# A change to a kernel

A Trainium2 kernel in Tile. Each change is traced through the code before it is run; then its result is given, and at the end why.

## The inputs

The reference program's inputs, by name, type and shape:

~~~text
x: float32 [8, 512, 256]
ctx_1024: float32 [8, 64, 256]
mask_Bx1x1xS2_ff0: float32 [8, 1, 1, 64]
L0_xattn_wq: float32 [256, 256]
L0_xattn_bq: float32 [256]
L0_xattn_wk: float32 [256, 256]
L0_xattn_bk: float32 [256]
L0_xattn_wv: float32 [256, 256]
L0_xattn_bv: float32 [256]
L0_xattn_wo: float32 [256, 256]
L0_xattn_bo: float32 [256]
L0_ffn_w_router: float32 [256]
L0_ffn_w_block: float32 [256, 256]
L1_xattn_Wq: float32 [256, 256]
L1_xattn_bq: float32 [256]
L1_xattn_Wk: float32 [256, 256]
L1_xattn_bk: float32 [256]
L1_xattn_Wv: float32 [256, 256]
L1_xattn_bv: float32 [256]
L1_xattn_Wo: float32 [256, 256]
L1_xattn_bo: float32 [256]
L1_ffn_gate_w: float32 [8, 256]
L1_ffn_gate_up_proj: float32 [8, 2048, 256]
L1_ffn_down_proj: float32 [8, 256, 1024]
~~~

## The kernel

This version passes the check below.

~~~python
from contextlib import ExitStack
import concourse.bass as bass
import concourse.tile as tile
from concourse import mybir
from concourse.masks import make_identity
from concourse._compat import with_exitstack
F32 = mybir.dt.float32
AF = mybir.ActivationFunctionType
ALU = mybir.AluOpType
AX = mybir.AxisListType
PSUM = bass.MemoryType.PSUM
P = 128
B = 8
S = 512
SK = 64
D = 256
H = 16
DK = 16
NC = D // P
HC = H // NC
TB = S // P
NT = B * TB
KEEP = 384
E = 8
TOPK = 2
FF = 1024
NF = FF // P
EPS = 1e-5
VW = 2 * (DK + 1)
@with_exitstack
def xattn_ffn_kernel(ctx: ExitStack, tc: tile.TileContext, a: dict, out: bass.AP):
    nc = tc.nc
    keep = ctx.enter_context(tc.tile_pool(name="keep", bufs=1))
    x_sb = keep.tile([P, NT, D], F32, name="x_sb")
    xnT4 = keep.tile([P, NC, NT * P], F32, name="xnT4")
    comb = keep.tile([P, NT, E], F32, name="comb")
    wpool = ctx.enter_context(tc.tile_pool(name="wpool", bufs=1))
    x_t = a["x"].rearrange("b (t p) d -> b p t d", p=P)
    def load_expert(pool, e):
        wgu = pool.tile([P, NC, 2 * FF], F32, tag="wgu", name=f"wgu_{e}")
        wdn = pool.tile([P, NF, D], F32, tag="wdn", name=f"wdn_{e}")
        for c in range(NC):
            nc.sync.dma_start(wgu[:, c, :], a["guT"][e, c * P : (c + 1) * P, :])
        nc.sync.dma_start(wdn, a["dnT"][e].rearrange("(f p) d -> p f d", p=P))
        return wgu, wdn
    with ExitStack() as front:
        const = front.enter_context(tc.tile_pool(name="const", bufs=1))
        work = front.enter_context(tc.tile_pool(name="work", bufs=2))
        small = front.enter_context(tc.tile_pool(name="small", bufs=4))
        ps_m = front.enter_context(tc.tile_pool(name="ps_m", bufs=3, space=PSUM))
        ps_s = front.enter_context(tc.tile_pool(name="ps_s", bufs=2, space=PSUM))
        ps_t = front.enter_context(tc.tile_pool(name="ps_t", bufs=3, space=PSUM))
        def load_mat(name):
            w = const.tile([P, NC, D], F32, name=f"w_{name}")
            nc.gpsimd.dma_start(w, a[name].rearrange("(c p) o -> p c o", p=P))
            return w
        def load_col(name):
            v = const.tile([P, NC], F32, name=f"c_{name}")
            nc.gpsimd.dma_start(v, a[name])
            return v
        def load_row(name):
            v = const.tile([P, D], F32, name=f"r_{name}")
            nc.gpsimd.dma_start(v, a[name].partition_broadcast(P))
            return v
        ctxT = const.tile([P, NC, B, 2, SK], F32, name="ctxT")
        nc.sync.dma_start(x_sb[:, 0:TB, :], x_t[0])
        for r in range(2):
            for c in range(NC):
                nc.sync.dma_start(
                    ctxT[:, c, :, r, :],
                    a["ctxT"][c * P : (c + 1) * P, :].rearrange("p (b k) -> p b k", b=B),
                )
        layers = []
        for l in range(2):
            layers.append(
                {
                    **{n: load_mat(f"{n}{l}") for n in ("wk", "wv", "wq", "wo")},
                    **{n: load_col(f"{n}{l}") for n in ("bk", "bq")},
                    **{n: load_row(f"{n}{l}") for n in ("bv", "bo")},
                }
            )
        for b in range(1, B):
            nc.sync.dma_start(x_sb[:, b * TB : (b + 1) * TB, :], x_t[b])
        w_block = load_mat("w_block")
        w_router = load_col("w_router")
        gwT = const.tile([P, NC, E], F32, name="gwT")
        nc.gpsimd.dma_start(gwT, a["gwT"].rearrange("(c p) e -> p c e", p=P))
        maskb = const.tile([P, B, SK], F32, name="maskb")
        nc.gpsimd.dma_start(
            maskb.rearrange("p b k -> p (b k)"), a["mask"].partition_broadcast(P)
        )
        first_expert = load_expert(wpool, 0)
        ident = const.tile([P, P], F32, name="ident")
        make_identity(nc, ident)
        headm = const.tile([P, HC], F32, name="headm")
        nc.gpsimd.memset(headm, 1.0)
        nc.gpsimd.affine_select(
            out=headm, in_=headm, compare_op=ALU.is_ge, fill=0.0,
            base=0, pattern=[[-DK, HC]], channel_multiplier=1,
        )
        nc.gpsimd.affine_select(
            out=headm, in_=headm, compare_op=ALU.is_ge, fill=0.0,
            base=DK - 1, pattern=[[DK, HC]], channel_multiplier=-1,
        )
        before = const.tile([P, S], F32, name="before")
        nc.gpsimd.memset(before, 1.0)
        nc.gpsimd.affine_select(
            out=before, in_=before, compare_op=ALU.is_gt, fill=0.0,
            base=S - P, pattern=[[-1, S]], channel_multiplier=1,
        )
        lower = const.tile([P, E, E], F32, name="lower")
        nc.gpsimd.memset(lower, 1.0)
        nc.gpsimd.affine_select(
            out=lower, in_=lower, compare_op=ALU.is_gt, fill=0.0,
            base=0, pattern=[[1, E], [-1, E]], channel_multiplier=0,
        )
        mhalf = const.tile([P, TB], F32, name="mhalf")
        nc.gpsimd.memset(mhalf, -0.5)
        wr_b = const.tile([P, NC, P], F32, name="wr_b")
        for c in range(NC):
            nc.vector.tensor_copy(wr_b[:, c, :], w_router[:, c : c + 1].to_broadcast([P, P]))
        nc.vector.tensor_scalar_mul(maskb, maskb, -1000000000.0)
        def keys_values(l, w):
            nc.vector.tensor_scalar_mul(w["bq"], w["bq"], 0.25)
            kT = const.tile([P, NC, B, SK], F32, name=f"kT_{l}")
            for c in range(NC):
                ps = ps_m.tile([P, B, SK], F32, tag="m", name=f"ps_k_{l}_{c}")
                for k in range(NC):
                    nc.tensor.matmul(
                        ps,
                        lhsT=w["wk"][:, k, c * P : (c + 1) * P],
                        rhs=ctxT[:, k, :, 0, :],
                        start=(k == 0),
                        stop=(k == NC - 1),
                    )
                nc.vector.tensor_scalar_add(kT[:, c], ps, w["bk"][:, c : c + 1])
            vbd = const.tile([P, B, H // 2, VW], F32, name=f"vbd_{l}")
            nc.gpsimd.memset(vbd, 0.0)
            for r in range(2):
                o = r * (DK + 1)
                nc.gpsimd.memset(vbd[r * SK : (r + 1) * SK, :, :, o + DK : o + DK + 1], 1.0)
            bv = w["bv"].rearrange("p (j r d) -> p j r d", r=2, d=DK)
            for b in range(B):
                ps = ps_m.tile([P, H // 2, 2, DK], F32, tag="m", name=f"ps_v_{l}_{b}")
                for k in range(NC):
                    nc.tensor.matmul(
                        ps.rearrange("p j r d -> p (j r d)"),
                        lhsT=ctxT[:, k, b, :, :].rearrange("p r k -> p (r k)"),
                        rhs=w["wv"][:, k, :],
                        start=(k == 0),
                        stop=(k == NC - 1),
                    )
                for r in range(2):
                    rows, o = slice(r * SK, (r + 1) * SK), r * (DK + 1)
                    nc.vector.tensor_tensor(
                        vbd[rows, b, :, o : o + DK], ps[rows, :, r, :], bv[rows, :, r, :], ALU.add
                    )
            w["kT"], w["vbd"] = kT, vbd
        def layernorm(b, ph):
            mv = small.tile([P, TB, nc.vector.BN_AGGR_DIM], F32, tag="mv", name=f"mv_{ph}_{b}")
            for t in range(TB):
                st = small.tile([P, nc.vector.BN_STATS_DIM], F32, tag="st", name=f"st_{ph}_{b}_{t}")
                nc.vector.bn_stats(st, x_sb[:, b * TB + t, :])
                nc.vector.bn_aggr(mv[:, t, :], st)
            ve = small.tile([P, TB], F32, tag="ve", name=f"ve_{ph}_{b}")
            nc.vector.tensor_scalar_add(ve, mv[:, :, 1], EPS)
            rstd = small.tile([P, TB], F32, tag="rstd", name=f"rstd_{ph}_{b}")
            nc.gpsimd.tensor_tensor(rstd, ve, mhalf, ALU.pow)
            xn = work.tile([P, TB, D], F32, tag="xn", name=f"xn_{ph}_{b}")
            for t in range(TB):
                nc.vector.tensor_scalar(
                    xn[:, t, :],
                    x_sb[:, b * TB + t, :],
                    mv[:, t, 0:1],
                    rstd[:, t : t + 1],
                    ALU.subtract,
                    ALU.mult,
                )
            return xn
        def transposed(xn, dst, b, ph):
            for c in range(NC):
                ps = ps_t.tile([P, S], F32, tag="t", name=f"ps_x_{ph}_{b}_{c}")
                for t in range(TB):
                    nc.tensor.transpose(
                        ps[:, t * P : (t + 1) * P], xn[:, t, c * P : (c + 1) * P], ident
                    )
                nc.scalar.copy(dst[:, c, :], ps)
        def attention_in(b, ph, w):
            xn = layernorm(b, ph)
            for t in range(TB):
                nc.gpsimd.tensor_tensor(
                    x_sb[:, b * TB + t, :], x_sb[:, b * TB + t, :], w["bo"], ALU.add
                )
            xT = work.tile([P, NC, S], F32, tag="xT", name=f"xT_{ph}_{b}")
            transposed(xn, xT, b, ph)
            qT = work.tile([P, NC, S], F32, tag="qT", name=f"qT_{ph}_{b}")
            for c in range(NC):
                ps = ps_m.tile([P, S], F32, tag="m", name=f"ps_q_{ph}_{b}_{c}")
                for k in range(NC):
                    nc.tensor.matmul(
                        ps,
                        lhsT=w["wq"][:, k, c * P : (c + 1) * P],
                        rhs=xT[:, k, :],
                        start=(k == 0),
                        stop=(k == NC - 1),
                    )
                nc.scalar.activation(
                    qT[:, c, :], ps, AF.Identity, bias=w["bq"][:, c : c + 1], scale=0.25
                )
            kbd = work.tile([P, NC, HC, SK], F32, tag="kbd", name=f"kbd_{ph}_{b}")
            for c in range(NC):
                nc.vector.tensor_tensor(
                    kbd[:, c],
                    w["kT"][:, c, b, :].unsqueeze(1).to_broadcast([P, HC, SK]),
                    headm.unsqueeze(2).to_broadcast([P, HC, SK]),
                    ALU.mult,
                )
            return qT, kbd
        def attention_tile(b, t, ph, w, qT, kbd, masked):
            n = f"{ph}_{b}_{t}"
            rows = slice(t * P, (t + 1) * P)
            cx = work.tile([P, NC, HC // 2, 2, DK], F32, tag="cx", name=f"cx_{n}")
            for c in range(NC):
                sc = ps_s.tile([P, HC, SK], F32, tag="s", name=f"sc_{n}_{c}")
                nc.tensor.matmul(
                    sc.rearrange("p h k -> p (h k)"),
                    lhsT=qT[:, c, rows],
                    rhs=kbd[:, c].rearrange("p h k -> p (h k)"),
                    start=True,
                    stop=True,
                )
                ex = work.tile([P, HC, SK], F32, tag="ex", name=f"ex_{n}_{c}", bufs=3)
                src = sc
                if masked:
                    nc.vector.tensor_tensor(
                        ex, sc, maskb[:, b, :].unsqueeze(1).to_broadcast([P, HC, SK]), ALU.add
                    )
                    src = ex
                mx = small.tile([P, HC], F32, tag="mx", name=f"mx_{n}_{c}")
                nc.vector.tensor_reduce(mx, src, AX.X, ALU.max)
                nc.vector.tensor_tensor(
                    ex, src, mx.unsqueeze(2).to_broadcast([P, HC, SK]), ALU.subtract
                )
                nc.scalar.activation(ex, ex, AF.Exp)
                pt = ps_t.tile([P, HC // 2, P], F32, tag="t", name=f"pt_{n}_{c}")
                for j in range(HC // 2):
                    nc.tensor.transpose(
                        pt[:, j, :],
                        ex[:, 2 * j : 2 * j + 2, :].rearrange("p h k -> p (h k)"),
                        ident,
                    )
                pT = work.tile([P, HC // 2, P], F32, tag="pT", name=f"pT_{n}_{c}")
                nc.scalar.copy(pT, pt)
                po = ps_m.tile([P, HC // 2, 2, DK + 1], F32, tag="m", name=f"po_{n}_{c}")
                for j in range(HC // 2):
                    nc.tensor.matmul(
                        po[:, j].rearrange("p r d -> p (r d)"),
                        lhsT=pT[:, j, :],
                        rhs=w["vbd"][:, b, c * (HC // 2) + j, :],
                        start=True,
                        stop=True,
                    )
                rs = small.tile([P, HC // 2, 2, 1], F32, tag="rs", name=f"rs_{n}_{c}")
                nc.vector.reciprocal(rs, po[:, :, :, DK : DK + 1])
                nc.vector.tensor_tensor(
                    cx[:, c],
                    po[:, :, :, 0:DK],
                    rs.to_broadcast([P, HC // 2, 2, DK]),
                    ALU.mult,
                )
            ct = ps_t.tile([P, NC, P], F32, tag="t", name=f"ct_{n}")
            for c in range(NC):
                nc.tensor.transpose(ct[:, c, :], cx[:, c].rearrange("p j r d -> p (j r d)"), ident)
            cT = work.tile([P, NC, P], F32, tag="cT", name=f"cT_{n}")
            nc.scalar.copy(cT, ct)
            py = ps_m.tile([P, D], F32, tag="m", name=f"py_{n}")
            for c in range(NC):
                nc.tensor.matmul(
                    py, lhsT=cT[:, c, :], rhs=w["wo"][:, c, :], start=(c == 0), stop=(c == NC - 1)
                )
            nc.vector.tensor_tensor(x_sb[:, b * TB + t, :], py, x_sb[:, b * TB + t, :], ALU.add)
        def attention(ph, w, masked):
            ready = attention_in(0, ph, w)
            for b in range(B):
                qT, kbd = ready
                if b + 1 < B:
                    ready = attention_in(b + 1, ph, w)
                for t in range(TB):
                    attention_tile(b, t, ph, w, qT, kbd, masked)
        keys_values(0, layers[0])
        attention(0, layers[0], False)
        keys_values(1, layers[1])
        for b in range(B):
            xn = layernorm(b, 1)
            xT = work.tile([P, NC, S], F32, tag="xT", name=f"xT_1_{b}")
            transposed(xn, xT, b, 1)
            ps = ps_s.tile([P, S], F32, tag="s", name=f"ps_r_{b}")
            for c in range(NC):
                nc.tensor.matmul(
                    ps, lhsT=wr_b[:, c, :], rhs=xT[:, c, :], start=(c == 0), stop=(c == NC - 1)
                )
            srow = work.tile([P, TB, P], F32, tag="qT", name=f"srow_{b}")
            nc.scalar.copy(srow.rearrange("p t q -> p (t q)"), ps)
            junk = work.tile([P, TB, P], F32, tag="kbd", name=f"junk_{b}")
            nc.vector.tensor_tensor(
                junk, srow, ident.unsqueeze(1).to_broadcast([P, TB, P]), ALU.mult
            )
            scol = small.tile([P, TB], F32, tag="scol", name=f"scol_{b}")
            nc.vector.tensor_reduce(scol, junk, AX.X, ALU.add)
            more = small.tile([P, TB], F32, tag="more", name=f"more_{b}")
            ties = small.tile([P, TB], F32, tag="ties", name=f"ties_{b}")
            sflat = srow.rearrange("p t q -> p (t q)")
            jflat = junk.rearrange("p t q -> p (t q)")
            for t in range(TB):
                nc.vector.tensor_scalar(
                    jflat, sflat, scol[:, t : t + 1], None, ALU.is_gt, ALU.add,
                    accum_out=more[:, t : t + 1],
                )
                nc.vector.scalar_tensor_tensor(
                    jflat[:, : (t + 1) * P],
                    sflat[:, : (t + 1) * P],
                    scol[:, t : t + 1],
                    before[:, S - (t + 1) * P :],
                    ALU.is_equal,
                    ALU.mult,
                    accum_out=ties[:, t : t + 1],
                )
            nc.vector.tensor_tensor(more, more, ties, ALU.add)
            sel = small.tile([P, TB], F32, tag="sel", name=f"sel_{b}")
            nsel = small.tile([P, TB], F32, tag="nsel", name=f"nsel_{b}")
            nc.vector.tensor_scalar(sel, more, float(KEEP), None, ALU.is_lt)
            nc.vector.tensor_scalar(nsel, more, float(KEEP), None, ALU.is_ge)
            for t in range(TB):
                py = ps_m.tile([P, D], F32, tag="m", name=f"pf_{b}_{t}")
                for c in range(NC):
                    nc.tensor.matmul(
                        py,
                        lhsT=xT[:, c, t * P : (t + 1) * P],
                        rhs=w_block[:, c, :],
                        start=(c == 0),
                        stop=(c == NC - 1),
                    )
                ge = work.tile([P, D], F32, tag="cx", name=f"ge_{b}_{t}")
                nc.scalar.activation(ge, py, AF.Gelu_apprx_tanh)
                xt = x_sb[:, b * TB + t, :]
                nc.vector.scalar_tensor_tensor(
                    ge, ge, sel[:, t : t + 1], xt, ALU.mult, ALU.add
                )
                nc.vector.scalar_tensor_tensor(
                    xt, xn[:, t, :], nsel[:, t : t + 1], ge, ALU.mult, ALU.add
                )
        attention(2, layers[1], True)
        lg = const.tile([P, NT, E], F32, name="lg")
        for b in range(B):
            xn = layernorm(b, 3)
            transposed(xn, xnT4[:, :, b * S : (b + 1) * S], b, 3)
            ps = ps_m.tile([P, TB, E], F32, tag="m", name=f"ps_g_{b}")
            for t in range(TB):
                for c in range(NC):
                    nc.tensor.matmul(
                        ps[:, t, :],
                        lhsT=xnT4[:, c, b * S + t * P : b * S + (t + 1) * P],
                        rhs=gwT[:, c, :],
                        start=(c == 0),
                        stop=(c == NC - 1),
                    )
            nc.vector.tensor_copy(lg[:, b * TB : (b + 1) * TB, :], ps)
        hf = NT // 2
        shape = [P, hf, E, E]
        for g in range(2):
            l = lg[:, g * hf : (g + 1) * hf, :]
            mine = l.unsqueeze(3).to_broadcast(shape)
            theirs = l.unsqueeze(2).to_broadcast(shape)
            high = work.tile(shape, F32, tag="xT", name=f"high_{g}")
            tie = work.tile(shape, F32, tag="qT", name=f"tie_{g}")
            nc.vector.tensor_tensor(high, theirs, mine, ALU.is_gt)
            nc.vector.tensor_tensor(tie, theirs, mine, ALU.is_equal)
            nc.vector.tensor_tensor(tie, tie, lower.unsqueeze(1).to_broadcast(shape), ALU.mult)
            nc.vector.tensor_tensor(high, high, tie, ALU.add)
            rank = small.tile([P, hf, E], F32, tag="rank", name=f"rank_{g}", bufs=2)
            nc.vector.tensor_reduce(rank, high, AX.X, ALU.add)
            nc.vector.tensor_scalar(rank, rank, float(TOPK), None, ALU.is_lt)
            gm = small.tile([P, hf], F32, tag="gm", name=f"gm_{g}", bufs=2)
            nc.vector.tensor_reduce(gm, l, AX.X, ALU.max)
            nc.vector.tensor_tensor(
                l, l, gm.unsqueeze(2).to_broadcast([P, hf, E]), ALU.subtract
            )
            nc.scalar.activation(l, l, AF.Exp)
            nc.vector.tensor_tensor(l, l, rank, ALU.mult)
            gs = small.tile([P, hf], F32, tag="gs", name=f"gs_{g}", bufs=2)
            nc.vector.tensor_reduce(gs, l, AX.X, ALU.add)
            nc.vector.reciprocal(gs, gs)
            nc.vector.tensor_tensor(
                comb[:, g * hf : (g + 1) * hf, :],
                l,
                gs.unsqueeze(2).to_broadcast([P, hf, E]),
                ALU.mult,
            )
    wpool2 = ctx.enter_context(tc.tile_pool(name="wpool2", bufs=1))
    moe = ctx.enter_context(tc.tile_pool(name="moe", bufs=2))
    ps_gu = ctx.enter_context(tc.tile_pool(name="ps_gu", bufs=5, space=PSUM))
    ps_o = ctx.enter_context(tc.tile_pool(name="ps_o", bufs=3, space=PSUM))
    out_t = out.rearrange("b (t p) d -> b p t d", p=P)
    def gate_up(e, b, wgu):
        h = moe.tile([P, NF, S], F32, tag="h", name=f"h_{e}_{b}")
        for f in range(NF):
            pair = []
            for half in range(2):
                ps = ps_gu.tile([P, S], F32, tag="gu", name=f"gu_{e}_{b}_{f}_{half}")
                o = half * FF + f * P
                for c in range(NC):
                    nc.tensor.matmul(
                        ps,
                        lhsT=wgu[:, c, o : o + P],
                        rhs=xnT4[:, c, b * S : (b + 1) * S],
                        start=(c == 0),
                        stop=(c == NC - 1),
                    )
                pair.append(ps)
            sg = moe.tile([P, S], F32, tag="sg", name=f"sg_{e}_{b}_{f}")
            nc.scalar.activation(sg, pair[0], AF.Silu)
            nc.vector.tensor_tensor(h[:, f, :], sg, pair[1], ALU.mult)
        return h
    def down(e, b, wdn, h):
        for t in range(TB):
            ps = ps_o.tile([P, D], F32, tag="o", name=f"o_{e}_{b}_{t}")
            for f in range(NF):
                nc.tensor.matmul(
                    ps,
                    lhsT=h[:, f, t * P : (t + 1) * P],
                    rhs=wdn[:, f, :],
                    start=(f == 0),
                    stop=(f == NF - 1),
                )
            i = b * TB + t
            nc.vector.scalar_tensor_tensor(
                x_sb[:, i, :], ps, comb[:, i, e : e + 1], x_sb[:, i, :], ALU.mult, ALU.add
            )
            if e == E - 1:
                nc.sync.dma_start(out_t[b, :, t, :], x_sb[:, i, :])
    weights = first_expert
    pending = None
    for e in range(E):
        ahead = load_expert(wpool if e % 2 else wpool2, e + 1) if e + 1 < E else None
        for b in range(B):
            h = gate_up(e, b, weights[0])
            if pending is not None:
                down(*pending)
            pending = (e, b, weights[1], h)
        weights = ahead
    down(*pending)
def kernel(**inputs):
    import numpy as _np
    import concourse.bacc as _bacc
    import concourse.tile as _tile
    from concourse import mybir as _mybir
    from concourse.bass_utils import run_bass_kernel_spmd as _run
    g = {k: _np.asarray(v) for k, v in inputs.items()}
    def cols(v):
        return v.reshape(NC, P).T
    lay = {
        "x": g["x"],
        "ctxT": g["ctx_1024"].reshape(B * SK, D).T,
        "mask": g["mask_Bx1x1xS2_ff0"].reshape(B * SK),
        "w_router": cols(g["L0_ffn_w_router"]),
        "w_block": g["L0_ffn_w_block"],
        "gwT": g["L1_ffn_gate_w"].T,
        "guT": g["L1_ffn_gate_up_proj"].transpose(0, 2, 1),
        "dnT": g["L1_ffn_down_proj"].transpose(0, 2, 1),
    }
    for n in "qkvo":
        lay[f"w{n}0"] = g[f"L0_xattn_w{n}"].T
        lay[f"w{n}1"] = g[f"L1_xattn_W{n}"]
        for l in range(2):
            bias = g[f"L{l}_xattn_b{n}"]
            lay[f"b{n}{l}"] = cols(bias) if n in "qk" else bias
    nc = _bacc.Bacc("TRN2", target_bir_lowering=False, num_devices=1)
    arrays, args = {}, {}
    for name, v in lay.items():
        v = _np.ascontiguousarray(v)
        arrays[f"in_{name}_dram"] = v
        args[name] = nc.dram_tensor(
            f"in_{name}_dram", v.shape, _mybir.dt.from_np(v.dtype), kind="ExternalInput"
        ).ap()
    out = nc.dram_tensor("out_0_dram", (B, S, D), F32, kind="ExternalOutput").ap()
    with _tile.TileContext(nc) as tc:
        xattn_ffn_kernel(tc, args, out)
    r = _run(nc, [arrays], core_ids=[0])
    return r.results[0]["out_0_dram"]
~~~

## The check

Each version is built for the chip and then run in the instruction-level simulator with its race detector on. The run must end, and the outputs must be finite and agree with the reference within bounds. A version can fail by a data race, a semaphore race, a deadlock, NaN or inf, wrong values, a read of memory that it has not written, or a refusal by the build. The simulator fills memory that was never written with NaN and refuses most reads of bytes that still belong to an earlier tile. Tile gives a tile its slot at its first write; tiles of one tag take their slots in the order in which the code first writes them, while other ready work may be reordered; a deadlock over slots is found when the kernel is built.

## Change 1, to the kernel above

~~~diff
--- before.py
+++ after.py
@@ -1,10 +1,11 @@
-from contextlib import ExitStack
+from contextlib import ExitStack, nullcontext
 import concourse.bass as bass
 import concourse.tile as tile
 from concourse import mybir
 from concourse.masks import make_identity
 from concourse._compat import with_exitstack
 F32 = mybir.dt.float32
+I32 = mybir.dt.int32
 AF = mybir.ActivationFunctionType
 ALU = mybir.AluOpType
 AX = mybir.AxisListType
@@ -26,23 +27,27 @@
 FF = 1024
 NF = FF // P
 EPS = 1e-5
+QROWS = B * S
+RW = D + 4
+NFULL = 25
+NREST = 21
+BIG = 65536.0
 VW = 2 * (DK + 1)
 @with_exitstack
 def xattn_ffn_kernel(ctx: ExitStack, tc: tile.TileContext, a: dict, out: bass.AP):
     nc = tc.nc
     keep = ctx.enter_context(tc.tile_pool(name="keep", bufs=1))
     x_sb = keep.tile([P, NT, D], F32, name="x_sb")
-    xnT4 = keep.tile([P, NC, NT * P], F32, name="xnT4")
-    comb = keep.tile([P, NT, E], F32, name="comb")
-    wpool = ctx.enter_context(tc.tile_pool(name="wpool", bufs=1))
+    ident = keep.tile([P, P], F32, name="ident")
+    make_identity(nc, ident)
+    job_e = keep.tile([P, NFULL + NREST], F32, name="job_e")
+    jobs = keep.tile([P, 2, NFULL + NREST], I32, name="jobs")
+    pad = keep.tile([P, NREST], I32, name="pad")
+    wpool = ctx.enter_context(tc.tile_pool(name="wpool", bufs=2))
+    dram = ctx.enter_context(tc.tile_pool(name="dram", bufs=1, space=bass.MemoryType.DRAM))
+    xs = dram.tile([E * QROWS + 2 * P, RW], F32, name="xs")
     x_t = a["x"].rearrange("b (t p) d -> b p t d", p=P)
-    def load_expert(pool, e):
-        wgu = pool.tile([P, NC, 2 * FF], F32, tag="wgu", name=f"wgu_{e}")
-        wdn = pool.tile([P, NF, D], F32, tag="wdn", name=f"wdn_{e}")
-        for c in range(NC):
-            nc.sync.dma_start(wgu[:, c, :], a["guT"][e, c * P : (c + 1) * P, :])
-        nc.sync.dma_start(wdn, a["dnT"][e].rearrange("(f p) d -> p f d", p=P))
-        return wgu, wdn
+    out_t = out.rearrange("b (t p) d -> b p t d", p=P)
     with ExitStack() as front:
         const = front.enter_context(tc.tile_pool(name="const", bufs=1))
         work = front.enter_context(tc.tile_pool(name="work", bufs=2))
@@ -89,9 +94,6 @@
         nc.gpsimd.dma_start(
             maskb.rearrange("p b k -> p (b k)"), a["mask"].partition_broadcast(P)
         )
-        first_expert = load_expert(wpool, 0)
-        ident = const.tile([P, P], F32, name="ident")
-        make_identity(nc, ident)
         headm = const.tile([P, HC], F32, name="headm")
         nc.gpsimd.memset(headm, 1.0)
         nc.gpsimd.affine_select(
@@ -156,7 +158,7 @@
                         vbd[rows, b, :, o : o + DK], ps[rows, :, r, :], bv[rows, :, r, :], ALU.add
                     )
             w["kT"], w["vbd"] = kT, vbd
-        def layernorm(b, ph):
+        def layernorm(b, ph, xn=None):
             mv = small.tile([P, TB, nc.vector.BN_AGGR_DIM], F32, tag="mv", name=f"mv_{ph}_{b}")
             for t in range(TB):
                 st = small.tile([P, nc.vector.BN_STATS_DIM], F32, tag="st", name=f"st_{ph}_{b}_{t}")
@@ -166,7 +168,8 @@
             nc.vector.tensor_scalar_add(ve, mv[:, :, 1], EPS)
             rstd = small.tile([P, TB], F32, tag="rstd", name=f"rstd_{ph}_{b}")
             nc.gpsimd.tensor_tensor(rstd, ve, mhalf, ALU.pow)
-            xn = work.tile([P, TB, D], F32, tag="xn", name=f"xn_{ph}_{b}")
+            if xn is None:
+                xn = work.tile([P, TB, D], F32, tag="xn", name=f"xn_{ph}_{b}")
             for t in range(TB):
                 nc.vector.tensor_scalar(
                     xn[:, t, :],
@@ -350,104 +353,347 @@
                     xt, xn[:, t, :], nsel[:, t : t + 1], ge, ALU.mult, ALU.add
                 )
         attention(2, layers[1], True)
-        lg = const.tile([P, NT, E], F32, name="lg")
-        for b in range(B):
-            xn = layernorm(b, 3)
-            transposed(xn, xnT4[:, :, b * S : (b + 1) * S], b, 3)
+        rt = front.enter_context(tc.tile_pool(name="rt", bufs=1))
+        ids = const.tile([P, NT], I32, name="ids")
+        nc.gpsimd.iota(ids, pattern=[[P, NT]], base=0, channel_multiplier=1)
+        tri = const.tile([P, P], F32, name="tri")
+        nc.gpsimd.memset(tri, 1.0)
+        nc.gpsimd.affine_select(
+            out=tri, in_=tri, compare_op=ALU.is_gt, fill=0.0,
+            base=0, pattern=[[1, P]], channel_multiplier=-1,
+        )
+        ones = const.tile([P, P], F32, name="ones")
+        nc.gpsimd.memset(ones, 1.0)
+        qbase = const.tile([P, TB, E], F32, name="qbase")
+        for e in range(E):
+            nc.gpsimd.memset(qbase[:, :, e : e + 1], float(e * QROWS))
+        eno = const.tile([P, E], F32, name="eno")
+        for e in range(E):
+            nc.gpsimd.memset(eno[:, e : e + 1], float(e))
+        seen = const.tile([P, TB + 1, E], F32, name="seen")
+        nc.vector.memset(seen[:, TB, :], 0.0)
+        def route(b):
+            for t in range(TB):
+                nc.sync.dma_start(out_t[b, :, t, :], x_sb[:, b * TB + t, :])
+            xr = rt.tile([P, TB, RW], F32, tag="xr", name=f"xr_{b}", bufs=2)
+            layernorm(b, 3, xr[:, :, 0:D])
+            xT = work.tile([P, NC, S], F32, tag="xT", name=f"xT_3_{b}")
+            transposed(xr, xT, b, 3)
             ps = ps_m.tile([P, TB, E], F32, tag="m", name=f"ps_g_{b}")
             for t in range(TB):
                 for c in range(NC):
                     nc.tensor.matmul(
                         ps[:, t, :],
-                        lhsT=xnT4[:, c, b * S + t * P : b * S + (t + 1) * P],
+                        lhsT=xT[:, c, t * P : (t + 1) * P],
                         rhs=gwT[:, c, :],
                         start=(c == 0),
                         stop=(c == NC - 1),
                     )
-            nc.vector.tensor_copy(lg[:, b * TB : (b + 1) * TB, :], ps)
-        hf = NT // 2
-        shape = [P, hf, E, E]
-        for g in range(2):
-            l = lg[:, g * hf : (g + 1) * hf, :]
+            l = rt.tile([P, TB, E], F32, tag="l", name=f"l_{b}")
+            nc.vector.tensor_copy(l, ps)
+            shape = [P, TB, E, E]
             mine = l.unsqueeze(3).to_broadcast(shape)
             theirs = l.unsqueeze(2).to_broadcast(shape)
-            high = work.tile(shape, F32, tag="xT", name=f"high_{g}")
-            tie = work.tile(shape, F32, tag="qT", name=f"tie_{g}")
+            high = rt.tile(shape, F32, tag="high", name=f"high_{b}")
+            tie = rt.tile(shape, F32, tag="tie", name=f"tie_{b}")
             nc.vector.tensor_tensor(high, theirs, mine, ALU.is_gt)
             nc.vector.tensor_tensor(tie, theirs, mine, ALU.is_equal)
             nc.vector.tensor_tensor(tie, tie, lower.unsqueeze(1).to_broadcast(shape), ALU.mult)
             nc.vector.tensor_tensor(high, high, tie, ALU.add)
-            rank = small.tile([P, hf, E], F32, tag="rank", name=f"rank_{g}", bufs=2)
-            nc.vector.tensor_reduce(rank, high, AX.X, ALU.add)
-            nc.vector.tensor_scalar(rank, rank, float(TOPK), None, ALU.is_lt)
-            gm = small.tile([P, hf], F32, tag="gm", name=f"gm_{g}", bufs=2)
+            sel = rt.tile([P, TB, E], F32, tag="sel4", name=f"sel4_{b}")
+            nc.vector.tensor_reduce(sel, high, AX.X, ALU.add)
+            nc.vector.tensor_scalar(sel, sel, float(TOPK), None, ALU.is_lt)
+            nc.vector.tensor_copy(seen[:, 0, :], seen[:, TB, :])
+            for t in range(TB):
+                nc.vector.tensor_tensor(seen[:, t + 1, :], seen[:, t, :], sel[:, t, :], ALU.add)
+            pc = ps_m.tile([P, TB, E], F32, tag="m", name=f"pc_{b}")
+            nc.tensor.matmul(pc, lhsT=tri, rhs=sel, start=True, stop=False)
+            nc.tensor.matmul(pc, lhsT=ones, rhs=seen[:, 0:TB, :], start=False, stop=True)
+            gm = rt.tile([P, TB], F32, tag="gm", name=f"gm_{b}")
             nc.vector.tensor_reduce(gm, l, AX.X, ALU.max)
             nc.vector.tensor_tensor(
-                l, l, gm.unsqueeze(2).to_broadcast([P, hf, E]), ALU.subtract
+                l, l, gm.unsqueeze(2).to_broadcast([P, TB, E]), ALU.subtract
             )
             nc.scalar.activation(l, l, AF.Exp)
-            nc.vector.tensor_tensor(l, l, rank, ALU.mult)
-            gs = small.tile([P, hf], F32, tag="gs", name=f"gs_{g}", bufs=2)
+            nc.vector.tensor_tensor(l, l, sel, ALU.mult)
+            gs = rt.tile([P, TB], F32, tag="gs", name=f"gs_{b}")
             nc.vector.tensor_reduce(gs, l, AX.X, ALU.add)
             nc.vector.reciprocal(gs, gs)
             nc.vector.tensor_tensor(
-                comb[:, g * hf : (g + 1) * hf, :],
-                l,
-                gs.unsqueeze(2).to_broadcast([P, hf, E]),
-                ALU.mult,
-            )
-    wpool2 = ctx.enter_context(tc.tile_pool(name="wpool2", bufs=1))
+                l, l, gs.unsqueeze(2).to_broadcast([P, TB, E]), ALU.mult
+            )
+            place = rt.tile([P, TB, E], F32, tag="place", name=f"place_{b}")
+            nc.vector.tensor_tensor(place, pc, qbase, ALU.add)
+            nc.vector.scalar_tensor_tensor(place, place, -BIG, sel, ALU.add, ALU.mult)
+            ends = rt.tile([P, TB, 2], F32, tag="ends", name=f"ends_{b}")
+            nc.vector.tensor_reduce(ends[:, :, 0], place, AX.X, ALU.min)
+            first = rt.tile([P, TB, E], F32, tag="first", name=f"first_{b}")
+            nc.vector.tensor_tensor(
+                first, place, ends[:, :, 0:1].to_broadcast([P, TB, E]), ALU.is_equal
+            )
+            other = rt.tile([P, TB, E], F32, tag="other", name=f"other_{b}")
+            nc.vector.tensor_tensor(other, sel, first, ALU.subtract)
+            both = rt.tile([P, TB, E], F32, tag="both", name=f"both_{b}")
+            nc.vector.tensor_tensor(both, place, other, ALU.mult)
+            nc.vector.tensor_reduce(ends[:, :, 1], both, AX.X, ALU.min)
+            slots = rt.tile([P, TB, 2], I32, tag="slots", name=f"slots_{b}")
+            nc.vector.tensor_scalar_add(slots, ends, BIG)
+            nc.vector.tensor_copy(
+                xr[:, :, D : D + 1].bitcast(I32), ids[:, b * TB : (b + 1) * TB].unsqueeze(2)
+            )
+            for mask, src, col in (
+                (first, eno.unsqueeze(1).to_broadcast([P, TB, E]), 1),
+                (first, l, 2),
+                (other, l, 3),
+            ):
+                part = rt.tile([P, TB, E], F32, tag="part", name=f"part_{b}_{col}")
+                nc.vector.tensor_tensor(part, src, mask, ALU.mult)
+                nc.vector.tensor_reduce(xr[:, :, D + col], part, AX.X, ALU.add)
+            for t in range(TB):
+                for k in range(TOPK):
+                    nc.gpsimd.indirect_dma_start(
+                        out=xs,
+                        out_offset=bass.IndirectOffsetOnAxis(ap=slots[:, t, k : k + 1], axis=0),
+                        in_=xr[:, t, :],
+                        in_offset=None,
+                    )
+        for b in range(B):
+            route(b)
+        pn = ps_m.tile([P, E], F32, tag="m", name="pn")
+        nc.tensor.matmul(pn, lhsT=ones, rhs=seen[:, TB, :], start=True, stop=True)
+        cnt = const.tile([P, E], F32, name="cnt")
+        nc.vector.tensor_copy(cnt, pn)
+        def steps(name, n, first, step):
+            v = const.tile([P, n], F32, name=name)
+            nc.gpsimd.iota(
+                v, pattern=[[step, n]], base=first, channel_multiplier=0,
+                allow_small_or_imprecise_dtypes=True,
+            )
+            return v
+        def counted(name, v, thr, n, op):
+            m = rt.tile([P, E, n], F32, tag="m_" + name, name="m_" + name)
+            nc.vector.tensor_tensor(
+                m,
+                v.unsqueeze(2).to_broadcast([P, E, n]),
+                thr.unsqueeze(1).to_broadcast([P, E, n]),
+                op,
+            )
+            r = const.tile([P, E], F32, name=name)
+            nc.vector.tensor_reduce(r, m, AX.X, ALU.add)
+            return r
+        def before_of(name, v):
+            m = rt.tile([P, E, E], F32, tag="m_before", name="m_" + name)
+            nc.vector.tensor_tensor(m, v.unsqueeze(1).to_broadcast([P, E, E]), lower, ALU.mult)
+            r = const.tile([P, E], F32, name=name)
+            nc.vector.tensor_reduce(r, m, AX.X, ALU.add)
+            return r
+        def listed(name, n, upto):
+            j = steps("j_" + name, n, 0, 1)
+            m = rt.tile([P, n, E], F32, tag="ml_" + name, name="ml_" + name)
+            c = upto.unsqueeze(1).to_broadcast([P, n, E])
+            nc.vector.tensor_tensor(m, c, j.unsqueeze(2).to_broadcast([P, n, E]), ALU.is_le)
+            ex = const.tile([P, n], F32, name="ex_" + name)
+            nc.vector.tensor_reduce(ex, m, AX.X, ALU.add)
+            nc.vector.tensor_tensor(m, m, c, ALU.mult)
+            at = const.tile([P, n], F32, name="at_" + name)
+            nc.vector.tensor_reduce(at, m, AX.X, ALU.max)
+            nc.vector.tensor_tensor(at, j, at, ALU.subtract)
+            return ex, at
+        full = counted("full", cnt, steps("thr_f", 16, 256, 256), 16, ALU.is_ge)
+        full_b = before_of("full_b", full)
+        used = const.tile([P, E], F32, name="used")
+        nc.vector.tensor_scalar(used, full_b, -1.0, float(NFULL), ALU.mult, ALU.add)
+        nc.vector.tensor_tensor(used, used, full, ALU.min)
+        nc.vector.tensor_scalar_max(used, used, 0.0)
+        left = const.tile([P, E], F32, name="left")
+        nc.vector.scalar_tensor_tensor(left, used, -256.0, cnt, ALU.mult, ALU.add)
+        nc.vector.tensor_tensor(full, full, full_b, ALU.add)
+        ex_f, at_f = listed("f", NFULL, full)
+        rest = counted("rest", left, steps("thr_r", 32, 0, 128), 32, ALU.is_gt)
+        rest_b = before_of("rest_b", rest)
+        nc.vector.tensor_tensor(rest, rest, rest_b, ALU.add)
+        ex_r, at_r = listed("r", NREST, rest)
+        own = rt.tile([P, NREST, E], F32, tag="own", name="own")
+        own2 = rt.tile([P, NREST, E], F32, tag="own2", name="own2")
+        shape = [P, NREST, E]
+        nc.vector.tensor_tensor(
+            own,
+            eno.unsqueeze(1).to_broadcast(shape),
+            ex_r.unsqueeze(2).to_broadcast(shape),
+            ALU.is_equal,
+        )
+        nc.vector.tensor_tensor(own2, own, used.unsqueeze(1).to_broadcast(shape), ALU.mult)
+        row_r = const.tile([P, NREST], F32, name="row_r")
+        nc.vector.tensor_reduce(row_r, own2, AX.X, ALU.add)
+        nc.vector.tensor_tensor(own2, own, left.unsqueeze(1).to_broadcast(shape), ALU.mult)
+        nv = const.tile([P, NREST], F32, name="nv")
+        nc.vector.tensor_reduce(nv, own2, AX.X, ALU.add)
+        nc.vector.scalar_tensor_tensor(nv, at_r, -128.0, nv, ALU.mult, ALU.add)
+        nc.vector.tensor_scalar_mul(row_r, row_r, 256.0)
+        nc.vector.scalar_tensor_tensor(row_r, at_r, 128.0, row_r, ALU.mult, ALU.add)
+        nc.vector.scalar_tensor_tensor(row_r, ex_r, float(QROWS), row_r, ALU.mult, ALU.add)
+        nc.vector.tensor_scalar_min(row_r, row_r, float(E * QROWS))
+        nc.vector.tensor_scalar_mul(at_f, at_f, 256.0)
+        nc.vector.scalar_tensor_tensor(at_f, ex_f, float(QROWS), at_f, ALU.mult, ALU.add)
+        nc.vector.tensor_copy(job_e[:, 0:NFULL], ex_f)
+        nc.vector.tensor_scalar_min(job_e[:, NFULL:], ex_r, float(E - 1))
+        nc.vector.tensor_copy(jobs[:, 0, 0:NFULL], at_f)
+        nc.vector.tensor_copy(jobs[:, 0, NFULL:], row_r)
+        nc.vector.tensor_copy(jobs[:, 1, :], job_e)
+        part_no = const.tile([P, 1], F32, name="part_no")
+        nc.gpsimd.iota(
+            part_no, pattern=[[0, 1]], base=0, channel_multiplier=1,
+            allow_small_or_imprecise_dtypes=True,
+        )
+        nc.vector.tensor_tensor(nv, part_no.to_broadcast([P, NREST]), nv, ALU.is_ge)
+        nc.vector.tensor_scalar_mul(pad, nv, BIG)
     moe = ctx.enter_context(tc.tile_pool(name="moe", bufs=2))
-    ps_gu = ctx.enter_context(tc.tile_pool(name="ps_gu", bufs=5, space=PSUM))
-    ps_o = ctx.enter_context(tc.tile_pool(name="ps_o", bufs=3, space=PSUM))
-    out_t = out.rearrange("b (t p) d -> b p t d", p=P)
-    def gate_up(e, b, wgu):
-        h = moe.tile([P, NF, S], F32, tag="h", name=f"h_{e}_{b}")
+    ps_gu = ctx.enter_context(tc.tile_pool(name="ps_gu", bufs=4, space=PSUM))
+    ps_x = ctx.enter_context(tc.tile_pool(name="ps_x", bufs=2, space=PSUM))
+    ps_o = ctx.enter_context(tc.tile_pool(name="ps_o", bufs=2, space=PSUM))
+    out_rows = out.rearrange("b s d -> (b s) d")
+    gu_t = a["guT"].rearrange("e (c p) o -> e p c o", p=P)
+    dn_t = a["dnT"].rearrange("e (f p) o -> e p f o", p=P)
+    last = []
+    def load(j):
+        subs = 2 if j < NFULL else 1
+        with tc.issue_after(last.pop().ins) if last else nullcontext():
+            row = nc.sync.value_load(jobs[0:1, 0, j : j + 1], min_val=0, max_val=E * QROWS)
+            e = nc.sync.value_load(jobs[0:1, 1, j : j + 1], min_val=0, max_val=E - 1)
+        xg = moe.tile([P, 2, RW], F32, tag="xg", name=f"xg_{j}")
+        nc.sync.dma_start(
+            xg[:, 0:subs, :],
+            xs[bass.ds(row, subs * P), :].rearrange("(s p) w -> p s w", p=P),
+        )
+        wgu = wpool.tile([P, NC, 2 * FF], F32, tag="wgu", name=f"wgu_{j}")
+        wdn = wpool.tile([P, NF, D], F32, tag="wdn", name=f"wdn_{j}")
+        for c in range(NC):
+            nc.sync.dma_start(wgu[:, c, :], gu_t[bass.ds(e, 1), :, c, :].rearrange("e p o -> (e p) o"))
+        last.append(
+            nc.sync.dma_start(wdn, dn_t[bass.ds(e, 1), :, :, :].rearrange("e p f o -> (e p) f o"))
+        )
+        return xg, wgu, wdn
+    def enter(j, xg):
+        subs = 2 if j < NFULL else 1
+        ps = ps_x.tile([P, NC, 2, P], F32, tag="x", name=f"ps_x_{j}")
+        for c in range(NC):
+            for s in range(subs):
+                nc.tensor.transpose(ps[:, c, s, :], xg[:, s, c * P : (c + 1) * P], ident)
+        xT = moe.tile([P, NC, 2, P], F32, tag="xjT", name=f"xjT_{j}")
+        nc.scalar.copy(xT[:, :, 0:subs, :], ps[:, :, 0:subs, :])
+        tok = moe.tile([P, 2], I32, tag="tok", name=f"tok_{j}", bufs=3)
+        idc = xg[:, 0:subs, D].bitcast(I32)
+        if j < NFULL:
+            nc.vector.tensor_copy(tok[:, 0:subs], idc)
+        else:
+            nc.vector.tensor_tensor(
+                tok[:, 0:1], idc, pad[:, j - NFULL : j - NFULL + 1], ALU.max
+            )
+        wt = moe.tile([P, 2], F32, tag="wt", name=f"wt_{j}", bufs=3)
+        wt2 = moe.tile([P, 2], F32, tag="wt2", name=f"wt2_{j}")
+        ej = job_e[:, j : j + 1]
+        nc.vector.scalar_tensor_tensor(
+            wt[:, 0:subs], xg[:, 0:subs, D + 1], ej, xg[:, 0:subs, D + 2], ALU.is_equal, ALU.mult
+        )
+        nc.vector.scalar_tensor_tensor(
+            wt2[:, 0:subs], xg[:, 0:subs, D + 1], ej, xg[:, 0:subs, D + 3],
+            ALU.not_equal, ALU.mult,
+        )
+        nc.vector.tensor_tensor(wt[:, 0:subs], wt[:, 0:subs], wt2[:, 0:subs], ALU.add)
+        return xT, tok, wt
+    def gate_up_full(j, xT, wgu):
+        hT = moe.tile([P, NF, 2 * P], F32, tag="hT", name=f"hT_{j}")
         for f in range(NF):
-            pair = []
+            ps = ps_gu.tile([P, 2, 2 * P], F32, tag="gu", name=f"gu_{j}_{f}")
             for half in range(2):
-                ps = ps_gu.tile([P, S], F32, tag="gu", name=f"gu_{e}_{b}_{f}_{half}")
                 o = half * FF + f * P
                 for c in range(NC):
                     nc.tensor.matmul(
-                        ps,
+                        ps[:, half, :],
                         lhsT=wgu[:, c, o : o + P],
-                        rhs=xnT4[:, c, b * S : (b + 1) * S],
+                        rhs=xT[:, c].rearrange("p s q -> p (s q)"),
                         start=(c == 0),
                         stop=(c == NC - 1),
                     )
+            sg = moe.tile([P, 4 * P], F32, tag="sg", name=f"sg_{j}_{f}")
+            nc.scalar.activation(sg[:, 0 : 2 * P], ps[:, 0, :], AF.Silu)
+            nc.vector.tensor_tensor(hT[:, f, :], sg[:, 0 : 2 * P], ps[:, 1, :], ALU.mult)
+        return hT
+    def gate_up_rest(j, xT, wgu):
+        hT = moe.tile([P, NF, 2 * P], F32, tag="hT", name=f"hT_{j}")
+        h = moe.tile([P, FF], F32, tag="h", name=f"h_{j}")
+        for n in range(2):
+            pair = []
+            for half in range(2):
+                o = half * FF + n * 4 * P
+                ps = ps_gu.tile([P, 4 * P], F32, tag="gu", name=f"gr_{j}_{n}_{half}")
+                for c in range(NC):
+                    nc.tensor.matmul(
+                        ps,
+                        lhsT=xT[:, c, 0, :],
+                        rhs=wgu[:, c, o : o + 4 * P],
+                        start=(c == 0),
+                        stop=(c == NC - 1),
+                    )
                 pair.append(ps)
-            sg = moe.tile([P, S], F32, tag="sg", name=f"sg_{e}_{b}_{f}")
+            sg = moe.tile([P, 4 * P], F32, tag="sg", name=f"sg_{j}_{n}")
             nc.scalar.activation(sg, pair[0], AF.Silu)
-            nc.vector.tensor_tensor(h[:, f, :], sg, pair[1], ALU.mult)
-        return h
-    def down(e, b, wdn, h):
-        for t in range(TB):
-            ps = ps_o.tile([P, D], F32, tag="o", name=f"o_{e}_{b}_{t}")
+            nc.vector.tensor_tensor(h[:, n * 4 * P : (n + 1) * 4 * P], sg, pair[1], ALU.mult)
+        return h, hT
+    def turn(j, h, hT):
+        for n in range(2):
+            ps = ps_x.tile([P, 4, P], F32, tag="x", name=f"ps_h_{j}_{n}")
+            for i in range(4):
+                f = n * 4 + i
+                nc.tensor.transpose(ps[:, i, :], h[:, f * P : (f + 1) * P], ident)
+            nc.scalar.copy(hT[:, n * 4 : (n + 1) * 4, 0:P], ps)
+    def down(j, hT, wdn, tok, wt):
+        for s in range(2 if j < NFULL else 1):
+            ps = ps_o.tile([P, D], F32, tag="o", name=f"o_{j}_{s}")
             for f in range(NF):
                 nc.tensor.matmul(
                     ps,
-                    lhsT=h[:, f, t * P : (t + 1) * P],
+                    lhsT=hT[:, f, s * P : (s + 1) * P],
                     rhs=wdn[:, f, :],
                     start=(f == 0),
                     stop=(f == NF - 1),
                 )
-            i = b * TB + t
-            nc.vector.scalar_tensor_tensor(
-                x_sb[:, i, :], ps, comb[:, i, e : e + 1], x_sb[:, i, :], ALU.mult, ALU.add
-            )
-            if e == E - 1:
-                nc.sync.dma_start(out_t[b, :, t, :], x_sb[:, i, :])
-    weights = first_expert
+            was = moe.tile([P, D], F32, tag="was", name=f"was_{j}_{s}")
+            at = bass.IndirectOffsetOnAxis(ap=tok[:, s : s + 1], axis=0)
+            nc.gpsimd.indirect_dma_start(
+                out=was, out_offset=None, in_=out_rows, in_offset=at,
+                bounds_check=B * S - 1, oob_is_err=False,
+            )
+            now = moe.tile([P, D], F32, tag="now", name=f"now_{j}_{s}")
+            nc.vector.scalar_tensor_tensor(now, ps, wt[:, s : s + 1], was, ALU.mult, ALU.add)
+            nc.gpsimd.indirect_dma_start(
+                out=out_rows, out_offset=at, in_=now, in_offset=None,
+                bounds_check=B * S - 1, oob_is_err=False,
+            )
+    order = []
+    for i in range(NFULL):
+        order.append(i)
+        if i >= NFULL - NREST:
+            order.append(NFULL + i - (NFULL - NREST))
+    ahead = load(order[0])
+    entered = enter(order[0], ahead[0])
     pending = None
-    for e in range(E):
-        ahead = load_expert(wpool if e % 2 else wpool2, e + 1) if e + 1 < E else None
-        for b in range(B):
-            h = gate_up(e, b, weights[0])
-            if pending is not None:
-                down(*pending)
-            pending = (e, b, weights[1], h)
-        weights = ahead
+    for i, j in enumerate(order):
+        xg, wgu, wdn = ahead
+        xT, tok, wt = entered
+        if i + 1 < len(order):
+            ahead = load(order[i + 1])
+        if j < NFULL:
+            hT = gate_up_full(j, xT, wgu)
+        else:
+            h, hT = gate_up_rest(j, xT, wgu)
+        if i + 1 < len(order):
+            entered = enter(order[i + 1], ahead[0])
+        if pending is not None:
+            down(*pending)
+        if j >= NFULL:
+            turn(j, h, hT)
+        pending = (j, hT, wdn, tok, wt)
     down(*pending)
 def kernel(**inputs):
     import numpy as _np
~~~

### Trace

1. Hunks in order.
 - Imports and constants: `nullcontext`, `I32`, `RW = 260`, `NFULL = 25`, `NREST = 21`, `BIG = 65536`.
 - Pools: `xnT4`, `comb` and `wpool2` go. `ident` moves to `keep`; `job_e`, `jobs`, `pad` and DRAM tile `xs` [33024, 260] are new; `wpool` has two buffers.
 - `layernorm` may write into a caller's tile.
 - `route(b)`: stores x to `out`, ranks experts, forms queue slots, scatters rows to `xs`.
 - Job tables: `cnt`, `full`, `used`, `left`, `rest`, rows, masks.
 - Expert phase: 46 jobs, each with a dynamic load, transpose, gate/up, down, and a gather and scatter on `out`.

2. Space in the front phase, rounding each tile to 32 bytes.
 - `keep`: 32768+512+192+384+96 = 33952. `wpool`: 2*(16384+8192) = 49152.
 - `const`: old tiles without `ident` and `lg` come to 61984, plus 2784 new = 64768.
 - `work`: 2*20480+6144 = 47104. `small`: 11*32*4 = 1408.
 - `rt`: `xr` 8320, `high` and `tie` 2048, the list and count tiles 4608, the rest 1024, giving 16000.
 - The total is 212384, against about 208 KiB. It fits by a few hundred bytes. The Trainium skill's SBUF page says "≈208 KiB", so this margin is thin but positive.
 - PSUM: 3+2+3 = 8 banks in front, then 4+2+2 = 8.

3. Are the slots right?
 - `tri` is 1 where q > p, so `lhsT=tri` counts earlier partitions. `ones` with `seen[:, 0:TB, :]` adds earlier tiles. The second matmul has `start=False` over the same 32 columns, so it accumulates.
 - For b=0, `seen[:, TB, :]` is memset, then copied into `seen[:, 0, :]`. Later b carries the total.
 - `place` becomes (slot-65536)*sel, negative only for the two chosen. The min gives the lower expert, and `both` gives the other. Adding `BIG` restores integers below 32768, exact in fp32.
 - Slots are distinct, so no scatter repeats a destination. This closes.

4. Do 25 and 21 jobs always suffice?
 - There are 8192 assignments. Remainders modulo 256 sum to a multiple of 256, at most 8*255 = 2040, so at most 1792. The full blocks number at least 32-7 = 25, so every full job is real.
 - `left` sums to 8192-6400 = 1792. The ceilings in 128s total at most (1792+8*127)/128 = 21.9, so 21.
 - Thresholds reach 4096 in `thr_f` and 3968 in `thr_r`, enough for one expert with 4096 tokens.
 - An unused rest job has `ex_r` 8, row clamped to 32768 and expert 7. Reading 128 rows there stays inside 33024.

5. Does a rest job read rows that nothing wrote?
 - `xs` gets writes only from the scatters. A rest job reads 128 rows with perhaps fewer valid, and any unused job reads only unwritten rows. Those hold NaN.
 - `xg` row p NaN becomes column p in `ps_x`, a transpose; this relies on transpose mode moving values. The Trainium skill describes PE transpose as a matmul with `transpose_mode` on, against an identity, and says it writes the input dtype uncast; it does not state how NaN is moved. If it is computed as sums of products, every column of that tile becomes NaN.
 - With a moving transpose, `gate_up_rest` uses `lhsT=xT[:, c, 0, :]`, so token p only reaches output partition p. `turn` transposes back, and `down` again keeps token p in row p. NaN stays in padded rows.

6. Can a padded row reach `out`?
 - `tok` is `max(idc, pad)`; `pad` is 65536 where p >= nv. NaN bits read as int32 are either very large or negative, so the max is at least 65536, above `B * S - 1`.
 - The gather and the scatter have `oob_is_err=False`, so the row is skipped. Valid rows have `pad` 0 and keep their id.
 - For an unused job nv <= 0, so all rows are padded.
 - Weights: `wt` is NaN only in padded rows. Valid rows pick column D+2 if the job's expert is the first, else D+3. This closes for output values.

7. `was` in a rest job has skipped rows. The code's first five jobs are full and write both slots entirely. From job 25 on, skipped rows hold older contents, and `now` reads them. Whether the simulator takes the gather as a write of the whole tile is not shown; the result in those rows is dropped.

8. Slots and waits in the expert phase.
 - In trip i, `load(i+1)` needs the `wdn` slot of i-1, freed by `down(i-1)`, which the code writes later. `down(i-1)` comes behind `enter(i+1)` in the code, and of what `load(i+1)` loads `enter(i+1)` needs only `xg`. The `xg` DMA is issued before the `wdn` DMA on the sync queue, and its slot was freed by `enter(i-1)`. There is no cycle.
 - `tok` and `wt` live for i-1, i, i+1 with three buffers. `hT` lives for i-1 and i with two, and `hT_{i-2}` was used in trip i-1. `xjT` i+1 takes i-1's slot, done after its gate/up.
 - The last trip skips load and enter and ends in `down(*pending)`.
 - `issue_after` puts the next `value_load` behind the previous `wdn` DMA on the same engine, matching queue order.

9. PSUM groups: in `gate_up_full` both halves share a bank, but half 0 finishes its two matmuls before half 1's start clears bits, so no open partial sum is lost. Reads follow as Tile orders them per bank.

10. `out` is written by the sync DMAs in `route`, then gathered and scattered by jobs. Two jobs of different experts can name the same token, so gather j+1 must follow scatter j. The DMA page says the same queue does not order them. The accesses name whole `out_rows`, so tracking by tensor serialises them; the printed lines carry no manual wait. `out` is a kernel argument rather than a pool tile, so this rests on Tile recording its accesses.

11. Operand legality: no GpSimd instruction touches PSUM, indirect DMAs are on GpSimd, and the DMAs with runtime offsets do not cast. `bitcast` is between 4-byte types. The vector ops with a PSUM tensor have only one.

12. Weighing. Routing, counts, space and slots close. The riskiest new access is the load of unwritten `xs` rows; it is held to padded rows by the per-row data flow and kept out by `tok` and `bounds_check`. Remaining risks, in order: NaN refused or spread on the way, then skipped rows of `was`, then tracking of `out`. The forecast is a pass, with moderate confidence.

Verdict before the run: it passes the check (chance of passing: 62 in 100).

### Result

The version produced NaN or inf.

~~~text
NonfiniteError: xs_72 has 31980 nan elements, 96.09375%
~~~

## Trying a fix

Step 5 found it: the 31980 NaN of `xs_72` are 123 rows of 260, and 96.09375% makes the read 33280 elements, one rest job's 128 rows. Row positions depend on data, so all of `xs` needs finite values before the scatters; step 7's skipped `was` rows are given them too.

~~~diff
--- before.py
+++ after.py
@@ -355,4 +355,11 @@
         attention(2, layers[1], True)
         rt = front.enter_context(tc.tile_pool(name="rt", bufs=1))
+        xz = rt.tile([P, TB, RW], F32, tag="xr", name="xz", bufs=2)
+        nc.vector.memset(xz, 0.0)
+        for r in range(0, E * QROWS + 2 * P, S):
+            n = min(TB, (E * QROWS + 2 * P - r) // P)
+            nc.sync.dma_start(
+                xs[r : r + n * P, :].rearrange("(s p) w -> p s w", p=P), xz[:, 0:n, :]
+            )
         ids = const.tile([P, NT], I32, name="ids")
         nc.gpsimd.iota(ids, pattern=[[P, NT]], base=0, channel_multiplier=1)
@@ -660,4 +667,6 @@
                 )
             was = moe.tile([P, D], F32, tag="was", name=f"was_{j}_{s}")
+            if j >= NFULL:
+                nc.gpsimd.memset(was, 0.0)
             at = bass.IndirectOffsetOnAxis(ap=tok[:, s : s + 1], axis=0)
             nc.gpsimd.indirect_dma_start(
~~~

Sixty-four fills of 512 rows and one of 256 cover all 33024 rows of `xs`, and the scatters follow them as later writes of that tile. Padded rows become zero; `pad` still sends their ids to 65536. `xz` borrows an `xr` slot, so the few hundred spare bytes remain. The memset defines the skipped rows of `was`. The ordering of the gathers and scatters on `out` is the main risk left, so a pass is likely but not sure. Chance of passing: 75 in 100.

The patched version passed the check.

The run confirms that with `xs` zeroed first the check passes; the patched version was not run on a chip. The fill cures the fault. The need of the `was` memset is unproven. "all of `xs`" is too wide: rows 32896 to 33023 lie in no window. Scatters now wait for fills, and `route(1)` for the slot of `xz`. A bounded row gather into a zeroed `xg` in `load` would be another place for a fix; it was not run.

## Why change 1 failed

The rule is in the check text: a version can fail by a read of memory that it has not written, and here the load of such rows fails, whatever later becomes of the value. `pad` and `bounds_check` act only after the load. Here the simulator's NaN fill came back through the load. The kernel before the change had no `xs`, and it wrote all of `xnT4` before the experts read it.

Harm on a chip is unclear. Row masking would discard stale rows, but these pass through `nc.tensor.transpose`, and whether a NaN there spreads to other rows was not run.

The trace in hindsight. Step 5 reached the exact place, then asked only whether NaN could reach a valid row, and step 6 asked only about `out`. Neither applied the check's rule on unwritten memory to the load itself.

"Perhaps fewer valid" was too weak. Step 4's own counts, 1792 rows left and 21 jobs of 128, or 2688 row reads, prove 896 reads of unwritten rows on any input.

Step 5 reaches "NaN stays in padded rows" only under "a moving transpose", a condition that it leaves open. Step 12 put this load first among the risks, listed "NaN refused", and still forecast a pass.

To carry over. When a change reads fixed-size windows from memory that is filled only where the data says, as `xs` is by the scatters, compare the rows read with the rows written before the read. Under this check an unwritten row fails at the load, even if a later mask would drop it.
